# Deeper software pipeline for the routed-expert tile loop: four-slot rings, shared PSUM banks, and later transposes, down projections and stores

A Trainium2 kernel in raw Bass, reviewed for correctness before it was run.

## The reference

~~~python
import numpy as np
import jax
import jax.numpy as jnp
def _softmax(x, axis=-1):
    return jax.nn.softmax(x, axis=axis)
def _gelu(x):
    return jax.nn.gelu(x, approximate=True)
def _silu(x):
    return jax.nn.silu(x)
def _sigmoid(x):
    return jax.nn.sigmoid(x)
def _layernorm(x, axis=-1, eps=1e-05):
    m = jnp.mean(x, axis=axis, keepdims=True)
    v = jnp.var(x, axis=axis, keepdims=True)
    return (x - m) / jnp.sqrt(v + eps)
def _scatter_add(tgt, idx, src, axis=0):
    return tgt.at[idx].add(src)
def _segment_sum(src, seg, n):
    return jax.ops.segment_sum(src, seg, n)
kernel_name = 'mk_adaln_d1_jaxref_r4_9c84b6'
def setup_inputs(seed: int=0):
    np.random.seed(seed)
    _w = jnp.asarray
    def _L0_attn_setup():
        import jax, jax.numpy as jnp
        import numpy as np
        ROPE_THETA = 10000.0
        def rope(t, rot_dim):
            S = t.shape[-2]
            half = rot_dim // 2
            inv_freq = 1.0 / ROPE_THETA ** (jnp.arange(0, rot_dim, 2, dtype=jnp.float32) / rot_dim)
            freqs = jnp.arange(S, dtype=jnp.float32)[:, None] * inv_freq[None, :]
            freqs = jnp.repeat(freqs, 2, axis=-1)
            cos, sin = (jnp.cos(freqs), jnp.sin(freqs))
            t_rot, t_pass = (t[..., :rot_dim], t[..., rot_dim:])
            x = t_rot.reshape(*t_rot.shape[:-1], half, 2)
            rh = jnp.stack([-x[..., 1], x[..., 0]], axis=-1).reshape(t_rot.shape)
            t_rot = t_rot * cos + rh * sin
            return jnp.concatenate([t_rot, t_pass], axis=-1)
        def feature_map(x):
            norm = jnp.sqrt(jnp.sum(x * x, axis=-1, keepdims=True))
            return x / jnp.maximum(norm, 1e-12)
        key = jax.random.key(seed)
        kx, kwi, kwo = jax.random.split(key, 3)
        B, S, D = (8, 1024, 512)
        scale = 0.02
        return {'X': jax.random.normal(kx, (B, S, D), dtype=jnp.float32), 'W_in': jax.random.normal(kwi, (3 * D, D), dtype=jnp.float32) * scale, 'b_in': jnp.zeros((3 * D,), dtype=jnp.float32), 'W_out': jax.random.normal(kwo, (D, D), dtype=jnp.float32) * scale, 'b_out': jnp.zeros((D,), dtype=jnp.float32)}
    _L0_attn_in = _L0_attn_setup()
    def _L0_ffn_setup():
        import jax, jax.numpy as jnp
        import numpy as np
        H = 512
        E = 64
        I = 128
        SI = 128
        TOP_K = 8
        B, T = (2, 128)
        key = jax.random.key(seed)
        ks = jax.random.split(key, 8)
        s = 0.02
        return {'h': jax.random.normal(ks[0], (B, T, H), jnp.float32), 'gate_w': jax.random.normal(ks[1], (E, H), jnp.float32) * s, 'gu_w': jax.random.normal(ks[2], (E, 2 * I, H), jnp.float32) * s, 'dp_w': jax.random.normal(ks[3], (E, H, I), jnp.float32) * s, 'sh_gate_w': jax.random.normal(ks[4], (SI, H), jnp.float32) * s, 'sh_up_w': jax.random.normal(ks[5], (SI, H), jnp.float32) * s, 'sh_down_w': jax.random.normal(ks[6], (H, SI), jnp.float32) * s, 'sh_gate1_w': jax.random.normal(ks[7], (1, H), jnp.float32) * s}
    _L0_ffn_in = _L0_ffn_setup()
    _L0_c = _w((lambda *s: np.random.randn(*s).astype(np.float32) * 0.05)(4, 512))
    _L0_wmod = _w((lambda *s: np.random.randn(*s).astype(np.float32) * 0.05)(512, 6 * 512) * 512 ** (-0.5))
    _d = {'L0_attn_X': _L0_attn_in['X'], 'L0_attn_W_in': _L0_attn_in['W_in'], 'L0_attn_b_in': _L0_attn_in['b_in'], 'L0_attn_W_out': _L0_attn_in['W_out'], 'L0_attn_b_out': _L0_attn_in['b_out'], 'L0_ffn_gate_w': _L0_ffn_in['gate_w'], 'L0_ffn_gu_w': _L0_ffn_in['gu_w'], 'L0_ffn_dp_w': _L0_ffn_in['dp_w'], 'L0_ffn_sh_gate_w': _L0_ffn_in['sh_gate_w'], 'L0_ffn_sh_up_w': _L0_ffn_in['sh_up_w'], 'L0_ffn_sh_down_w': _L0_ffn_in['sh_down_w'], 'L0_ffn_sh_gate1_w': _L0_ffn_in['sh_gate1_w'], 'L0_c': _L0_c, 'L0_wmod': _L0_wmod}
    _x0 = _d['L0_attn_X']
    _d['L0_attn_X'] = jax.random.normal(jax.random.fold_in(jax.random.key(seed), 1), (4, 512, 512), dtype=_x0.dtype)
    del _x0
    return _d
def reference(L0_attn_X, L0_attn_W_in, L0_attn_b_in, L0_attn_W_out, L0_attn_b_out, L0_ffn_gate_w, L0_ffn_gu_w, L0_ffn_dp_w, L0_ffn_sh_gate_w, L0_ffn_sh_up_w, L0_ffn_sh_down_w, L0_ffn_sh_gate1_w, L0_c, L0_wmod):
    def _L0_attn_ref(X, W_in, b_in, W_out, b_out):
        import jax, jax.numpy as jnp
        import numpy as np
        ROPE_THETA = 10000.0
        def rope(t, rot_dim):
            S = t.shape[-2]
            half = rot_dim // 2
            inv_freq = 1.0 / ROPE_THETA ** (jnp.arange(0, rot_dim, 2, dtype=jnp.float32) / rot_dim)
            freqs = jnp.arange(S, dtype=jnp.float32)[:, None] * inv_freq[None, :]
            freqs = jnp.repeat(freqs, 2, axis=-1)
            cos, sin = (jnp.cos(freqs), jnp.sin(freqs))
            t_rot, t_pass = (t[..., :rot_dim], t[..., rot_dim:])
            x = t_rot.reshape(*t_rot.shape[:-1], half, 2)
            rh = jnp.stack([-x[..., 1], x[..., 0]], axis=-1).reshape(t_rot.shape)
            t_rot = t_rot * cos + rh * sin
            return jnp.concatenate([t_rot, t_pass], axis=-1)
        def feature_map(x):
            norm = jnp.sqrt(jnp.sum(x * x, axis=-1, keepdims=True))
            return x / jnp.maximum(norm, 1e-12)
        D = X.shape[-1]
        QKV = jnp.einsum('bsd,ed->bse', X, W_in) + b_in
        Q, K, V = jnp.split(QKV, 3, axis=-1)
        rot_dim = D // 2
        Q = rope(Q, rot_dim)
        K = rope(K, rot_dim)
        A = jnp.sum(feature_map(K) * V, axis=-2)
        Y = A[:, None, :] * Q
        Y = jnp.einsum('bsd,ed->bse', Y, W_out) + b_out
        return Y + X
    def _L0_ffn_ref(h, gate_w, gu_w, dp_w, sh_gate_w, sh_up_w, sh_down_w, sh_gate1_w):
        import jax, jax.numpy as jnp
        import numpy as np
        H = 512
        E = 64
        I = 128
        SI = 128
        TOP_K = 8
        B, T = (2, 128)
        Bb, Tt, Hh = h.shape
        x = h.reshape(Bb * Tt, Hh)
        N = x.shape[0]
        logits = x @ gate_w.T
        topv, topi = jax.lax.top_k(logits, TOP_K)
        rw = jax.nn.softmax(topv.astype(jnp.float32), axis=-1).astype(x.dtype)
        W = jnp.zeros((N, E), x.dtype).at[jnp.arange(N)[:, None], topi].set(rw)
        gu = jnp.einsum('nh,eih->nei', x, gu_w)
        gate, up = (gu[..., :I], gu[..., I:])
        inter = jax.nn.silu(gate) * up
        inter_w = inter * W[:, :, None]
        out = jnp.einsum('nei,ehi->nh', inter_w, dp_w)
        sh_inter = jax.nn.silu(x @ sh_gate_w.T) * (x @ sh_up_w.T)
        sh_out = sh_inter @ sh_down_w.T
        sh_g = jax.nn.sigmoid(x @ sh_gate1_w.T)
        out = out + sh_g * sh_out
        return out.reshape(Bb, Tt, Hh)
    x = L0_attn_X
    mod = (_silu(L0_c) @ L0_wmod).reshape(L0_c.shape[0], 6, 1, -1)
    sa, ca, ga, sb, cb, gb = (mod[:, 0], mod[:, 1], mod[:, 2], mod[:, 3], mod[:, 4], mod[:, 5])
    ga = (2 * (ga >= 0) - 1) * jnp.maximum(jnp.abs(ga), 0.25)
    gb = (2 * (gb >= 0) - 1) * jnp.maximum(jnp.abs(gb), 0.25)
    h = _layernorm(x, axis=-1) * (1 + ca) + sa
    x = x + ga * _L0_attn_ref(h, L0_attn_W_in, L0_attn_b_in, L0_attn_W_out, L0_attn_b_out)
    h = _layernorm(x, axis=-1) * (1 + cb) + sb
    x = x + gb * _L0_ffn_ref(h, L0_ffn_gate_w, L0_ffn_gu_w, L0_ffn_dp_w, L0_ffn_sh_gate_w, L0_ffn_sh_up_w, L0_ffn_sh_down_w, L0_ffn_sh_gate1_w)
    return x
_drawn_inputs = setup_inputs
def setup_inputs(seed=0):
    import zlib
    import numpy as np
    out = dict(_drawn_inputs(seed))
    spreads = {'L0_attn_b_in': (0.0, 0.312), 'L0_attn_b_out': (0.0, 0.35)}
    factors = {'L0_ffn_gate_w': 8.0,
     'L0_ffn_gu_w': 8.0,
     'L0_ffn_dp_w': 8.0,
     'L0_ffn_sh_gate_w': 8.0,
     'L0_ffn_sh_up_w': 8.0,
     'L0_ffn_sh_down_w': 8.0,
     'L0_ffn_sh_gate1_w': 8.0}
    for name, (base, spread) in spreads.items():
        noise = np.random.default_rng([zlib.crc32(name.encode()), seed]).standard_normal(out[name].shape)
        drawn = base * np.exp(spread * noise) if base else spread * noise
        out[name] = jnp.asarray(drawn.astype(out[name].dtype))
    for name, factor in factors.items():
        out[name] = (out[name] * factor).astype(out[name].dtype)
    return out
~~~

## The kernel before

This version passed the check below.

Parts that the change does not touch are left out, as marked.

~~~python
from contextlib import ExitStack
import numpy as np
import concourse.bass as bass
from concourse import mybir
ALU = mybir.AluOpType
ACT = mybir.ActivationFunctionType
F32 = mybir.dt.float32
BF16 = mybir.dt.bfloat16
I32 = mybir.dt.int32
U32 = mybir.dt.uint32
P = 128
BATCH = 4
SEQ = 512
D = 512
KC = D // P
TPB = SEQ // P
TOKENS = BATCH * SEQ
TILES = TOKENS // P
ROT = D // 2
HALF = ROT // 2
EXPERTS = 64
TOPK = 8
INNER = 128
EV = EXPERTS + 1
GU = 2 * INNER
WROW = KC * GU + D
WSLOTS = 4
SLOT_COLS = TOKENS // P
PAIRS = TOKENS * TOPK
XW = D + EXPERTS
EXPERT_TILES = TOKENS * TOPK // P + EXPERTS
PLAN = EXPERT_TILES + 8
ROUND = 8
AHEAD = 7
YBUFS = 4
ROUNDS = EXPERT_TILES // ROUND
assert AHEAD <= ROUND == PLAN - EXPERT_TILES
DUMMY_COL = EV * SLOT_COLS
BACK = 5
SOON = 2
FIRST_SUMS = 2 * BACK
EARLY = 2
LATE = TOPK - EARLY
BY_PE = 4
NMOD = 6
LN_EPS = 1e-5
NEG = -3.0e38
ROOT_GUESS = 1.8348545e-20
C_ID, C_TRI, C_TRI65, C_FLAT = 0, 128, 256, 256 + EV
CONSTS = C_FLAT + PLAN
PICKS = [(7, 6, 5), (4, 3), (2, 1), (0,)]
PARTS = [(1, 4), (4, 6), (6, 8), (8, 27), (27, 46), (46, EXPERTS + 1)]
PART_OF_TILE = [0, 0, 0, 1, 1, 2, 2, 5]
# ... lines 54 to 60 left out
def build(nc, x_in, w_in, b_col, b_row, w_out, b_out, gates, experts, c_t, w_mod, tables, rope_rows,
          rope_cols, out):
    slots = nc.dram_tensor("slot_table", [P * EXPERTS * SLOT_COLS, 1], I32)
    h2_rows = nc.dram_tensor("h2_rows", [TOKENS, XW], F32)
    y_rows = nc.dram_tensor("y_rows", [PAIRS, D], F32)
    h2t_kept = nc.dram_tensor("h2t_kept", [P, KC * SEQ], F32)
    mod_rows = nc.dram_tensor("mod_rows", [BATCH, NMOD * D], F32)
    ctx = ExitStack()
    with ctx:
        def sb(name, shape, dt=F32):
            return ctx.enter_context(nc.sbuf_tensor(name, shape, dt))
        def sem(name):
            return ctx.enter_context(nc.semaphore(name))
        x = sb("x", [P, TILES * D])
        front = sb("front", [P, KC * NMOD * D])
        region = [front[:, i * KC * D:(i + 1) * KC * D] for i in range(NMOD)]
        wmod = [region[i].rearrange("p (k d) -> p k d", k=KC) for i in (0, 3, 4, 1, 2, 5)]
        hT = region[0].rearrange("p (k s) -> p k s", k=KC)
        qT = region[1].rearrange("p (k s) -> p k s", k=KC)
        woa = region[2].rearrange("p (k s) -> p k s", k=KC)
        kv = region[3].rearrange("p (i d) -> p i d", i=TPB)
        kb, vb, rope_t, res_t = (region[4][:, i * D:(i + 1) * D] for i in range(4))
        rope_q = [region[5][:, D:2 * D], region[5][:, 2 * D:3 * D]]
        shared_w = sb("shared_w", [P, WROW])
        shared_act = sb("shared_act", [P, SEQ])
        shared_inter = sb("shared_inter", [P, SEQ])
        square_junk = shared_act[:, :]
        wqkv = sb("wqkv", [P, KC * 3 * D])
        win = wqkv[:, :].rearrange("p (k e) -> p k e", k=KC)
        down_w = [region[5][:, 3 * D:4 * D]]
        wo = sb("wo", [P, KC, D])
        kcos = sb("kcos", [P, TPB, ROT])
# ... lines 93 to 104 left out
        const = sb("const", [P, CONSTS])
        ident = const[:, C_ID:C_ID + P]
        tri_bf = sb("tri_bf", [P, P], BF16)
        ones_bf = sb("ones_bf", [P, P], BF16)
# ... lines 109 to 111 left out
        pair = sb("pair", [P, TILES, TOPK], I32)
        first_row = sb("first_row", [P, EXPERTS], I32)
        bqc = sb("bqc", [P, KC])
        cT = sb("cT", [P, KC * BATCH])
# ... lines 116 to 134 left out
        ntop = sb("ntop", [P, TPB])
        replaced = sb("replaced", [P, TPB, EXPERTS])
        mask = sb("mask", [P, TPB, EV], BF16)
        seen = sb("seen", [P, TPB + 1, EV], BF16)
        etop = sb("etop", [P, TPB, EXPERTS])
        wtok = sb("wtok", [P, TPB, EXPERTS])
        esum = sb("esum", [P, TPB])
        esh = sb("esh", [P, TPB])
        rsum = sb("rsum", [P, TPB])
        sh1 = sb("sh1", [P, TPB])
        gate_sh = sb("gate_sh", [P, TILES])
        rank_i = sb("rank_i", [P, TPB, EXPERTS], I32)
        rank_c = sb("rank_c", [P, TPB, EXPERTS], I32)
        key = sb("key", [P, TPB, EXPERTS])
        ktop = sb("ktop", [P, TILES, TOPK])
        spot = sb("spot", [P, TPB, TOPK], I32)
        spot_p = sb("spot_p", [P, TPB, TOPK], I32)
        spot_c = sb("spot_c", [P, TPB, TOPK], I32)
        place = [sb(f"place{i}", [P, TPB, TOPK], I32) for i in range(2)]
        arow = region[5][:, 0:D]
        count_f = sb("count_f", [EV, 1])
        count_i = sb("count_i", [EV, 1], I32)
# ... lines 157 to 159 left out
        cum = sb("cum", [EV, 1])
        past = sb("past", [EV, PLAN])
        plan_f = sb("plan_f", [1, 2, PLAN])
        plan = sb("plan", [1, 2, PLAN], I32)
        cum_i = sb("cum_i", [1, EV], I32)
        rounds_f = sb("rounds_f", [1, 1])
        rounds_i = sb("rounds_i", [1, 1], I32)
        xg = [front[:, i * XW:(i + 1) * XW] for i in range(ROUND)]
        gid = sb("gid", [P, ROUND], I32)
        sid = sb("sid", [P, ROUND], I32)
        wgt = sb("wgt", [P, ROUND])
        xT = [h2T[:, i, :].rearrange("p (k t) -> p k t", k=KC) for i in range(4)]
        act, inter, iT = ([region[5][:, (2 * j + i) * P:(2 * j + i + 1) * P] for i in range(2)] for j in range(3))
        yb = [region[4][:, i * D:(i + 1) * D] for i in range(YBUFS)]
        back_at = [((0, 1, 2), (9, 10, 11)), ((3, 4, 5), (12, 13, 14)), ((6, 7, 8), (23, 24, 25)),
                   ((16, 17, 18), (26, 27, 28)), ((20, 21, 22), (29, 30, 31))]
        back_half = [[(wqkv if h[0] >= 20 else front)[:, (h[0] % 20) * D:(h[0] % 20 + LATE // 2) * D]
                      .rearrange("p (k d) -> p k d", k=LATE // 2) for h in halves] for halves in back_at]
        back = [[half[:, k, :] for half in halves for k in range(LATE // 2)] for halves in back_half]
        early = ([wo[:, i, :] for i in range(4)] + [xn[:, i, :] for i in range(4)] + [h2[:, i, :] for i in range(4)]
                 + [rows_a[:, i, :] for i in range(3)] + [rows_b[:, i, :] for i in range(2)] + [bias_kv[:, i, :] for i in range(2)]
                 + [r[:, 2 * i:2 * i + 2, :].rearrange("p a c -> p (a c)") for r in (kcos, ksin) for i in range(2)]
                 + [qcos[:, :], qsin[:, :], shared_act[:, :], shared_inter[:, :]]
                 + [shared_w[:, i * D:(i + 1) * D] for i in range(3)] + [region[5][:, i * D:(i + 1) * D] for i in (2, 3)])
        early = [early[k * TILES:(k + 1) * TILES] for k in range(EARLY)]
        assert all(len(e) == TILES for e in early)
        modr = [h2[0:BATCH, 0:3, :], h2T[0:BATCH, 0:3, :]]
        bout_r = h2[0:BATCH, 3, :]
        first = [h2T[0:BATCH, 3, :], shared_inter[0:BATCH, :]]
        mod_t = [shared_w[0:BATCH, i * D:(i + 1) * D] for i in range(3)]
        bank = [ctx.enter_context(nc.psum_tensor(f"bank{i}", [P, 512], F32)) for i in range(8)]
        sum_bank = [bank[i] for i in (0, 1, 2, 3, 6)]
        QUAD = P // TPB
        mod_bank = [bank[m][0:BATCH, :] for m in (0, 1, 4)] + [bank[6][q * QUAD:q * QUAD + BATCH, :] for q in (2, 1, 0)]
        s_const = sem("s_const")
        s_cT = sem("s_cT")
        s_small = sem("s_small")
        s_wmod_part = [sem(f"s_wmod0_{k}") for k in range(KC)]
        s_wmod = [sem(f"s_wmod{i}") for i in range(NMOD)]
        s_x0 = sem("s_x0")
        s_x1 = sem("s_x1")
        s_xrest = sem("s_xrest")
        s_win = [sem("s_win_q"), sem("s_win_k"), sem("s_win_v")]
        s_att = sem("s_att")
        s_late = sem("s_late")
        s_modw = sem("s_modw")
        s_rows_a = sem("s_rows_a")
# ... lines 207 to 259 left out
        s_shd = sem("s_shd")
        s_sht = sem("s_sht")
        s_dw = sem("s_dw")
        s_h2 = sem("s_h2")
# ... lines 264 to 320 left out
        FIRST_TURN = (3, 5, 6, 7)
        LAST = BATCH - 1
        KEPT, HELD = 1, 2
# ... lines 324 to 328 left out
        HT = TPB // 2
# ... lines 330 to 340 left out
        def _(sp):
# ... lines 342 to 385 left out
            sp.wait_ge(s_fill, 3)
            sp.dma_start(slots[:, :].rearrange("(p c) w -> p (c w)", p=P), tbl[:, 0:EXPERTS * SLOT_COLS]).then_inc(s_prefill, 16)
            def next_rows_a(b):
                sp.wait_ge(s_woa, KC * b)
# ... lines 390 to 408 left out
            def load_w(e):
                slot = (e & (WSLOTS - 1)) * WROW
                sp.dma_start(wqkv[:, bass.ds(slot, WROW)], experts[bass.ds(e, 1)].rearrange("o p w -> (o p) w")).then_inc(s_w, 16)
            def load_table(i):
                a, b = PARTS[i]
# ... lines 414 to 436 left out
            def next_w(e):
                done = sp.value_load(cum_i[0:1, bass.ds(e - WSLOTS, 1)], min_val=1, max_val=EXPERT_TILES)
                sp.wait_ge(s_d, done)
                apart(sp)
                sp.wait_ge(s_w, 16 * e - 16)
# ... lines 442 to 463 left out
            for g in range(3, BACK):
                done = sp.value_load(cum_i[0:1, EXPERTS - BACK + g:EXPERTS - BACK + g + 1], min_val=1, max_val=EXPERT_TILES)
                sp.wait_ge(s_d, done)
                apart(sp)
                read_back(g, 1)
            def refill_second(g):
                sp.wait_ge(s_row3, g - BACK + 1)
                sp.wait_ge(s_pre, g - BACK + 1)
                read_back(g, 1)
            sp.wait_ge(s_w, 16 * EXPERTS)
            for g in range(BACK, BACK + SOON):
                refill_second(g)
            used = rounds_used(sp)
            for landed in s_sc:
                sp.wait_ge(landed, used * (16 * ROUND // YBUFS))
            apart(sp)
            for g in range(BACK):
# ... lines 481 to 493 left out
        def _(pool):
            pool.iota(tbl[:, :], pattern=[[0, DUMMY_COL + 1]], base=PAIRS, channel_multiplier=0).then_inc(s_fill, 1)
            pool.iota(pair[:, :, :], pattern=[[P * TOPK, TILES], [1, TOPK]], base=0, channel_multiplier=TOPK).then_inc(s_fill, 1)
            pool.iota(first_row[:, :], pattern=[[TOKENS, EXPERTS]], base=0, channel_multiplier=0).then_inc(s_fill, 1)
            def put_pair(b, i, k, done):
                pool.indirect_dma_start(
                    out=slots[:, :], out_offset=bass.IndirectOffsetOnAxis(ap=place[b % 2][:, i, k:k + 1], axis=0),
                    in_=pair[:, b * TPB + i, k:k + 1], in_offset=None).then_inc(done, 16)
            def scatter(b, first, last):
# ... lines 503 to 505 left out
            def scatter_picks(i, tiles):
                for k in PICKS[i]:
                    for n in tiles:
                        put_pair(LAST, n, k, s_scat_last[i])
            def landed(b, n):
                pool.wait_ge(s_scat[b % 2], 16 * (TOPK * TPB * (b // 2) + n))
            pool.wait_ge(s_prefill, 16)
            pool.wait_ge(s_fill, 3)
            for b in range(BATCH - 1):
                for n in range(0, TOPK * TPB, TOPK):
                    scatter(b, n, n + TOPK)
                    landed(b, n + TOPK)
            pool.wait_ge(s_place, LAST + 1)
            scatter_picks(0, range(HT))
            pool.wait_ge(s_place, LAST + 2)
            scatter_picks(0, range(HT, TPB))
            scatter_picks(1, range(TPB))
            def gather(t, s):
                if not (isinstance(t, int) and t < ROUND):
                    pool.wait_ge(s_T, t - ROUND + 1)
                    pool.wait_ge(s_wgt, t - ROUND + 1)
                apart(pool)
                pool.indirect_dma_start(
                    out=xg[s], out_offset=None, in_=h2_rows[:, :],
                    in_offset=bass.IndirectOffsetOnAxis(ap=gid[:, s:s + 1], axis=0),
                    bounds_check=TOKENS - 1, oob_is_err=False).then_inc(s_xg[s], 16)
            def put_rows(t, s):
                pool.wait_ge(s_sid, t + 1)
                pool.wait_ge(s_y, t + 1)
                apart(pool)
                pool.indirect_dma_start(
                    out=y_rows[:, :], out_offset=bass.IndirectOffsetOnAxis(ap=sid[:, s:s + 1], axis=0),
                    in_=yb[s % YBUFS], in_offset=None, bounds_check=PAIRS - 1,
                    oob_is_err=False).then_inc(s_sc[s % YBUFS], 16)
# ... lines 540 to 548 left out
            first_gathers(range(0, 3))
            pool.wait_ge(s_scat_last[0], 16 * TPB * len(PICKS[0]))
            scatter_picks(2, range(TPB))
            first_gathers(range(3, 5))
            pool.wait_ge(s_scat_last[1], 16 * TPB * len(PICKS[1]))
            scatter_picks(3, range(TPB))
            first_gathers(range(5, AHEAD))
            def round_pool(r):
                for s in range(ROUND):
                    for n in ([AHEAD, AHEAD + 1] if s == 0 else [s + AHEAD + 1] if s + 1 < ROUND else []):
                        pool.wait_ge(s_gid, r * ROUND + n + 1)
                        gather(r * ROUND + n, n % ROUND)
                    put_rows(r * ROUND + s, s)
            round_pool(0)
            used = rounds_used(pool)
            with pool.Fori(1, ROUNDS) as r:
                with pool.If(r < used):
                    round_pool(r)
            for n in range(AHEAD):
                pool.wait_ge(s_xg[n], used * 16 + 16)
            for k in range(EARLY):
                pool.wait_ge(s_early[k], 16 * TILES)
            for g in range(FIRST_SUMS, TILES):
                pool.tensor_tensor(early[0][g], early[0][g], early[1][g], ALU.add).then_inc(s_pool_sum, 1)
        @block.scalar
        def _(sc):
            sc.wait_ge(s_cT, 16)
            sc.activation(silu_c[:, :], cT[:, :], ACT.Silu).then_inc(s_silu, 1)
            def norm1(b):
                sc.wait_ge(s_mv, b + 1)
                if b:
# ... lines 580 to 584 left out
            def turned_h(b, part=range(KC)):
# ... lines 586 to 588 left out
                for c in part:
                    sc.wait_ge(s_tpA, KC * b + c + 1)
                    at = c * BATCH + b
                    sc.activation(hT[:, c, :], bank[c % 2 if b else FIRST_TURN[c]][:, :], ACT.Identity, bias=firstc[:, at:at + 1],
                                  scale=firstc[:, KC * BATCH + at:KC * BATCH + at + 1]).then_inc(s_hT, 1)
            def key_norms(b, tiles=range(TPB)):
                for i in tiles:
                    sc.wait_ge(s_kro, TPB * b + i + 1)
                    if i == 0 and b:
                        sc.wait_ge(s_rn, b)
                    if i == 0 and b == 2:
                        sc.wait_ge(s_shi, 1)
                    if i or b:
                        sc.wait_ge(s_ksq, TPB * b + i)
                    sc.activation(square_junk, kb, ACT.Square, accum_out=ksq[:, i:i + 1]).then_inc(s_ksq, 1)
            def take_q(b, part=range(KC)):
                if b:
                    sc.wait_ge(s_o, TPB * b)
                else:
                    sc.wait_ge(s_small, 32)
                for c in part:
# ... lines 610 to 619 left out
            def turned_h2(b, part=range(KC)):
                if b == HELD:
                    sc.wait_ge(s_kept, 16)
                elif b:
                    sc.wait_ge(s_shg, b)
                else:
                    sc.wait_ge(s_modw, 32)
                for c in part:
# ... lines 628 to 656 left out
            def shared_silu(b):
                sc.wait_ge(s_shg, b + 1)
                if b == KEPT:
                    sc.wait_ge(s_shi, 1)
                sc.wait_ge(s_ksq, TPB * (2 if b == 0 else BATCH))
                sc.activation(act_of[b], bank[gate_banks[b]][:, :], ACT.Silu).then_inc(s_shs, 1)
            norm1(0)
            turned_h(0)
# ... lines 665 to 669 left out
            for b in range(BATCH):
                if b + 1 < BATCH:
# ... lines 672 to 681 left out
                    take_q(b + 1, range(3, KC))
                else:
                    norm2_half(b, 0)
                    turned_h2_half(b, 0)
# ... lines 686 to 691 left out
                    shared_silu(0)
                if b + 2 < BATCH:
                    turned_h(b + 2, range(2, KC))
            for b in range(1, BATCH):
                shared_silu(b)
            def take_x(t, s):
                sc.wait_ge(s_T, t + 1)
                if not (isinstance(t, int) and t < 4):
                    sc.wait_ge(s_G, t - 3)
                sc.activation(h2T[:, s % 4, :], bank[s % 2][:, :], ACT.Copy).then_inc(s_xT, 1)
            def silu(t, s):
                sc.wait_ge(s_G, t + 1)
                if not (isinstance(t, int) and t < 2):
                    sc.wait_ge(s_in, t - 1)
                sc.activation(act[s % 2], bank[2 + s % 2][:, 0:INNER], ACT.Silu).then_inc(s_sl, 1)
            def own_pairs(t, r, s):
                col = sc.value_load(plan[0:1, 0, bass.ds(t, 1)], min_val=0, max_val=DUMMY_COL)
                if not (isinstance(t, int) and t < ROUND):
                    sc.wait_ge(s_in, t - ROUND + 1)
                    sc.wait_ge(s_sc[s % YBUFS], 16 * (ROUND // YBUFS) * r + 16 * (s // YBUFS - 1))
                e = ((col >> (SLOT_COLS.bit_length() - 1)) + (EXPERTS - 1)) & (EXPERTS - 1)
                sc.activation(wgt[:, s:s + 1], xg[s][:, bass.ds(e + D, 1)], ACT.Copy).then_inc(s_wgt, 1)
                sc.activation(sid[:, s:s + 1], tbl[:, bass.ds(col, 1)], ACT.Copy).then_inc(s_sid, 1)
            def round_act(r):
                for s in range(ROUND):
                    take_x(r * ROUND + s + 2, s + 2)
                    if not isinstance(r, int):
                        pass
                    elif s + 1 < ROUND:
                        sc.wait_ge(s_tbl[PART_OF_TILE[s]], 16)
                    else:
                        for i in range(3, len(PARTS)):
                            sc.wait_ge(s_tbl[i], 16)
                    own_pairs(r * ROUND + s, r, s)
                    silu(r * ROUND + s, s)
            take_x(0, 0)
            take_x(1, 1)
            sc.wait_ge(s_plan, 2)
            round_act(0)
            used = rounds_used(sc)
            with sc.Fori(1, ROUNDS) as r:
                with sc.If(r < used):
                    round_act(r)
        @block.vector
        def _(ve):
# ... lines 737 to 746 left out
            def one_over_root(t, n, to, last, cols=slice(0, TPB)):
# ... lines 748 to 750 left out
                for i in range(3):
                    step(t, ve.scalar_tensor_tensor(out=corr[:, n, cols], in0=to, scalar=-0.5, in1=to, op0=ALU.mult, op1=ALU.mult))
                    step(t, ve.tensor_tensor(corr[:, n, cols], corr[:, n, cols], var[:, n, cols], ALU.mult))
                    done = ve.scalar_tensor_tensor(out=to, in0=corr[:, n, cols], scalar=1.5, in1=to, op0=ALU.add, op1=ALU.mult)
                    if last is None or i < 2:
                        step(t, done)
                    else:
                        done.then_inc(last, 1)
            def stats1(b):
# ... lines 760 to 814 left out
            VA = TPB * 6 + 11
            VQ = 4 + 1
# ... lines 817 to 878 left out
            VD = 5 + TPB
# ... lines 880 to 916 left out
            VB = 3 * TPB + 12
# ... lines 918 to 983 left out
            VC = 3 + 3 * TPB
# ... lines 985 to 1011 left out
            def scale_down(b):
                ve.wait_ge(s_rows_g, 16 * BATCH)
                ve.wait_ge(s_shw, 16)
                ve.tensor_tensor(down_w[b], shared_w[:, KC * GU:WROW], rows_g[:, b, :], ALU.mult).then_inc(s_dw, 1)
            def shared_sum(b, tiles=range(TPB)):
                for i in tiles:
                    g = b * TPB + i
                    ve.wait_ge(s_shd, g + 1)
                    ve.scalar_tensor_tensor(out=x_at(g), in0=bank[down_banks[b][i]][:, :], scalar=gate_sh[:, g:g + 1],
                                            in1=x_at(g), op0=ALU.mult, op1=ALU.add).then_inc(s_sht, 1)
            def tokens(t, n):
                col = ve.value_load(plan[0:1, 0, bass.ds(t, 1)], min_val=0, max_val=DUMMY_COL)
# ... lines 1024 to 1049 left out
            for b in range(BATCH):
                if b + 1 < BATCH:
# ... lines 1052 to 1073 left out
                    if b == 0:
                        shared_inner(0)
                        scale_down(0)
                else:
                    tb, tc, td = Tally(s_vb, VB * b), Tally(s_vc, VC * b), Tally(s_vd, VD * b)
                    scale_down(1)
# ... lines 1080 to 1116 left out
                    ve.wait_ge(s_plan, 2)
                    first_tokens(range(0, 3))
                    shared_inner(HELD)
                    shared_sum(KEPT)
                    first_tokens(range(3, 5))
                    shared_inner(LAST)
                    shared_sum(HELD)
                    shared_sum(LAST)
                    ve.wait_ge(s_sht, TILES)
            def gated(t, s):
                ve.wait_ge(s_wgt, t + 1)
                ve.wait_ge(s_sl, t + 1)
                if not (isinstance(t, int) and t < 2):
                    ve.wait_ge(s_I, t - 1)
                ve.scalar_tensor_tensor(out=inter[s % 2], in0=bank[2 + s % 2][:, INNER:GU],
                                        scalar=wgt[:, s:s + 1], in1=act[s % 2],
                                        op0=ALU.mult, op1=ALU.mult).then_inc(s_in, 1)
            def take_y(t, r, s):
                ve.wait_ge(s_d, t + 1)
                if not (isinstance(t, int) and t < YBUFS):
                    ve.wait_ge(s_sc[s % YBUFS], 16 * (ROUND // YBUFS) * r + 16 * (s // YBUFS))
                ve.tensor_copy(yb[s % YBUFS], bank[4 + s % 2][:, :]).then_inc(s_y, 1)
            def take_inter(t, s):
                ve.wait_ge(s_I, t + 1)
                if not (isinstance(t, int) and t < 2):
                    ve.wait_ge(s_d, t - 1)
                ve.tensor_copy(iT[s % 2], bank[6 + s % 2][:, 0:P]).then_inc(s_iT, 1)
            LISTS = [(), (5,), (6,), (7, 8), (9, 10), (11, 12), (13,), (14,)]
            def first_lists(s):
                for n in LISTS[s]:
                    if n < AHEAD:
                        first_tokens([n])
                    else:
                        if n == AHEAD:
                            for i in range(3, len(PARTS)):
                                ve.wait_ge(s_tbl[i], 16)
                        tokens(n, n % ROUND)
            def round_ve(r):
                for s in range(ROUND):
                    t = r * ROUND + s
                    if isinstance(r, int):
                        first_lists(s)
                    else:
                        tokens(t + AHEAD, (s + AHEAD) % ROUND)
                    if not (isinstance(t, int) and t < 1):
                        take_inter(t - 1, (s - 1) % 2)
                    gated(t, s)
                    if not (isinstance(t, int) and t < 2):
                        take_y(t - 2, r if s >= 2 else r - 1, (s - 2) % ROUND)
            round_ve(0)
            used = rounds_used(ve)
            with ve.Fori(1, ROUNDS) as r:
                with ve.If(r < used):
                    round_ve(r)
            take_inter(used * ROUND - 1, ROUND - 1)
            take_y(used * ROUND - 2, used - 1, ROUND - 2)
            take_y(used * ROUND - 1, used - 1, ROUND - 1)
            tf = Tally(s_fm)
            def late_pair(g, into):
                part = back[g % BACK]
                ve.wait_ge(s_fl[g % BACK][1], 16 * (g // BACK + 1))
                step(tf, ve.tensor_tensor(part[4], part[4], part[5], ALU.add))
                ve.tensor_tensor(into[g], into[g], part[4], ALU.add).then_inc(s_pre, 1)
            def early_pair(g):
                ve.tensor_tensor(early[0][g], early[0][g], early[1][g], ALU.add).then_inc(s_esum, 1)
            for k in range(EARLY):
                ve.wait_ge(s_early[k], 16 * TILES)
            for g in range(BACK):
                late_pair(g, early[1])
# ... lines 1186 to 1188 left out
            for g in range(TILES):
                if g < FIRST_SUMS:
                    ve.wait_ge(s_esum, g + 1)
                else:
                    ve.wait_ge(s_pool_sum, g - FIRST_SUMS + 1)
                if g >= BACK:
# ... lines 1195 to 1201 left out
        def _(pe):
# ... lines 1203 to 1225 left out
            for c in range(KC):
                for i in range(TPB):
                    if c == 0:
                        pe.wait_ge(s_xn, i + 1)
                    mm = pe.transpose(bank[FIRST_TURN[c]][:, i * P:(i + 1) * P], xn[:, i, c * P:(c + 1) * P], ident)
                mm.then_inc(s_tpA, 1)
            pe.wait_ge(s_first, 1)
            for m in range(2):
                for c in range(KC):
                    at = (m * KC + c) * BATCH
                    mm = pe.transpose(bank[2][:, at:at + BATCH], first[m][:, c * P:(c + 1) * P], ident[0:BATCH, 0:BATCH])
            mm.then_inc(s_modT, 1)
            modulate(2)
            def turn_h(b, part=range(KC)):
                for c in part:
                    if c < 2 and b >= 2:
                        pe.wait_ge(s_h2T, KC * (b - 1))
                    if c < 2 and b:
                        pe.wait_ge(s_hT, KC * b)
                    if c >= 2:
# ... lines 1246 to 1251 left out
            def keys_values(b, *groups):
                pe.wait_ge(s_hT, KC * (b + 1))
                if b >= 2:
                    pe.wait_ge(s_sht, TPB)
                for i, j in groups or [(i, j) for i in range(TPB) for j in range(2)]:
                    if i or b:
# ... lines 1258 to 1343 left out
            def shared_gate_up(b, halves=range(2)):
# ... lines 1345 to 1349 left out
                if b == HELD:
                    pe.wait_ge(s_or, TPB * BATCH)
                pe.wait_ge(s_kvr, 2 * TPB * (2 if b == 0 else BATCH))
                if b == KEPT:
                    pe.wait_ge(s_sht, TPB)
                for j in halves:
                    for k in range(KC):
# ... lines 1357 to 1361 left out
            def shared_down(b, tiles=range(TPB)):
                pe.wait_ge(s_shi, b + 1)
                pe.wait_ge(s_dw, b + 1)
                for i in tiles:
                    if b == 0 and i >= 2:
                        pe.wait_ge(s_sht, i - 1)
                    if b == KEPT and i == 2:
                        pe.wait_ge(s_plan, 2)
                    if b == HELD and i >= 2:
                        pe.wait_ge(s_sht, TPB * KEPT + i - 1)
                    if b == LAST and i >= 2:
                        pe.wait_ge(s_sht, TPB * HELD + i - 1)
                    if b == LAST and i < 2:
                        pe.wait_ge(s_sht, TPB * KEPT + i + 3)
                    pe.matmul(bank[down_banks[b][i]][:, :], inter_of[b][:, i * P:(i + 1) * P], down_w[b],
                              start=True, stop=True).then_inc(s_shd, 1)
# ... lines 1378 to 1397 left out
            for m in range(2):
                for c in range(KC):
                    at = (m * KC + c) * BATCH
                    mm = pe.transpose(bank[0][:, at:at + BATCH], modr[1][:, m, c * P:(c + 1) * P], ident[0:BATCH, 0:BATCH])
            mm.then_inc(s_modT, 1)
            turn_sums(0)
# ... lines 1404 to 1407 left out
            for b in range(BATCH):
                for i in range(TPB):
                    project(b, i)
                    if i == 0 and b + 1 < BATCH:
                        turn_h(b + 1, range(2, KC))
                    if b == 1:
                        shared_down(0, range(i, i + 1))
                if b == LAST:
                    turn_h2_half(b, 0)
                    score_half(b, 0)
# ... lines 1418 to 1420 left out
                    rank(b, range(HT, TPB))
                else:
                    keys_values(b + 1, (0, 0), (0, 1), (1, 0))
                    turn_h2(b, range(0, 2))
# ... lines 1425 to 1452 left out
            shared_down(KEPT)
            shared_gate_up(LAST)
            shared_down(HELD)
            shared_down(LAST)
            def turn(t, r, s):
                pe.wait_ge(s_xg[s], 16 * (r + 1))
                if not (isinstance(t, int) and t < 2):
                    pe.wait_ge(s_xT, t - 1)
                for k in range(KC):
                    mm = pe.transpose(bank[s % 2][:, k * P:(k + 1) * P], xg[s][:, k * P:(k + 1) * P], ident)
                mm.then_inc(s_T, 1)
            def gate_up(t, s, w):
                for k in range(KC):
                    mm = pe.matmul(bank[2 + s % 2][:, 0:GU], xT[s % 4][:, k, :], wqkv[:, bass.ds(w + k * GU, GU)],
                                   start=(k == 0), stop=(k == KC - 1))
                mm.then_inc(s_G, 1)
            def down(t, s, w):
                pe.wait_ge(s_iT, t + 1)
                if not (isinstance(t, int) and t < 2):
                    pe.wait_ge(s_y, t - 1)
                pe.matmul(bank[4 + s % 2][:, :], iT[s % 2], wqkv[:, bass.ds(w + KC * GU, D)],
                          start=True, stop=True).then_inc(s_d, 1)
            def turn_inter(t, s):
                pe.wait_ge(s_in, t + 1)
                if not (isinstance(t, int) and t < 2):
                    pe.wait_ge(s_iT, t - 1)
                pe.transpose(bank[6 + s % 2][:, 0:P], inter[s % 2], ident).then_inc(s_I, 1)
            kept = [pe.alloc_register(n) for n in ("pe_last_but_one_at", "pe_last_at", "pe_next_at", "pe_next_loads")]
            def expert_of(t):
                e = pe.value_load(plan[0:1, 1, bass.ds(t, 1)], min_val=1, max_val=EXPERTS)
                return (e & (WSLOTS - 1)) * WROW, e * 16
            def round_pe(r):
                again = not isinstance(r, int)
                w, loaded = {}, {}
                if again:
                    for i in range(3):
                        w[i - 2] = pe.snap(kept[i], min_val=0, max_val=(WSLOTS - 1) * WROW)
                    loaded[0] = pe.snap(kept[3], min_val=16, max_val=16 * EXPERTS)
                else:
                    w[0], loaded[0] = expert_of(r * ROUND)
                for s in range(ROUND):
                    t = r * ROUND + s
                    turn(t + 2, r + (s + 2) // ROUND, (s + 2) % ROUND)
                    pe.wait_ge(s_w, loaded[s])
                    pe.wait_ge(s_xT, t + 1)
                    if not again and s == 0:
                        pe.wait_ge(s_sht, TPB * (HELD + 1))
                    gate_up(t, s, w[s])
                    w[s + 1], loaded[s + 1] = expert_of(t + 1)
                    if not again and s == 1:
                        pe.wait_ge(s_sht, TILES)
                    if again or t >= 1:
                        turn_inter(t - 1, (s - 1) % 2)
                    if again or t >= 2:
                        down(t - 2, (s - 2) % 2, w[s - 2])
                for i in range(3):
                    pe.reg_mov(kept[i], w[ROUND - 2 + i])
                pe.reg_mov(kept[3], loaded[ROUND])
            pe.wait_ge(s_plan, 2)
            pe.wait_ge(s_shi, BATCH)
            turn(0, 0, 0)
            turn(1, 0, 1)
            round_pe(0)
            used = rounds_used(pe)
            with pe.Fori(1, ROUNDS) as r:
                with pe.If(r < used):
                    round_pe(r)
            end = used * ROUND
            turn_inter(end - 1, 1)
            for n in range(2):
                down(end - 2 + n, n, pe.snap(kept[n], min_val=0, max_val=(WSLOTS - 1) * WROW))
            def late_row(g, k):
                pe.wait_ge(s_fl[g % BACK][k // (LATE // 2)], 16 * (g // BACK + 1))
                return pe.matmul(sum_bank[g % BACK][:, :], ident, back[g % BACK][k], start=(k == BY_PE - 1), stop=(k == BY_PE - 2))
            pe.wait_ge(s_xT, end + 2)
            apart(pe)
            for g in range(BACK):
                late_row(g, BY_PE - 1).then_inc(s_row3, 1)
            for g in range(TILES):
                if g >= BACK:
                    pe.wait_ge(s_fo, g - BACK + 1)
                    late_row(g, BY_PE - 1).then_inc(s_row3, 1)
                for k in range(BY_PE - 2):
                    late_row(g, k)
                late_row(g, BY_PE - 2).then_inc(s_ft, 1)
def _constants():
    c = np.zeros((P, CONSTS), np.float32)
# ... lines 1540 to 1551 left out
def _layout(i):
# ... lines 1553 to 1560 left out
    gu = np.concatenate([np.concatenate([g["L0_ffn_sh_gate_w"], g["L0_ffn_sh_up_w"]])[None], g["L0_ffn_gu_w"]])
    gu = gu.transpose(0, 2, 1).reshape(EV, KC, P, GU).transpose(0, 2, 1, 3).reshape(EV, P, KC * GU)
    dp = np.concatenate([g["L0_ffn_sh_down_w"][None], g["L0_ffn_dp_w"]]).transpose(0, 2, 1)
    experts = np.ascontiguousarray(np.concatenate([gu, dp], 2))
# ... lines 1565 to 1573 left out
def kernel(**inputs):
# ... lines 1575 to 1578 left out
    for name, a in _layout(inputs).items():
        arrays[f"in_{name}"] = a
        args.append(nc.dram_tensor(f"in_{name}", a.shape, mybir.dt.from_np(a.dtype), kind="ExternalInput").ap())
    out = nc.dram_tensor("out_dram", (TOKENS, D), F32, kind="ExternalOutput").ap()
# ... lines 1583 to 1586 left out
~~~

## The change

The change lengthens the distance between the stages of an expert tile, so that the tensor engine waits less often for the vector and scalar engines. The activation, gated product and transposed product each get a ring of four slots. Banks 2, 3, 6 and 7 each hold one tile's gate/up result and, beside it, that tile's transposed product. The transpose now runs two steps behind gate/up, the down projection four, and the scatter of the result rows two steps behind the pool's own step, with matching epilogues and carried weight offsets.

~~~diff
--- before.py
+++ after.py
@@ -32,8 +32,14 @@
 PLAN = EXPERT_TILES + 8
 ROUND = 8
 AHEAD = 7
 YBUFS = 4
+RING = 4
+TURN_AHEAD = 2
+FIRST_TURNS = [(n + TURN_AHEAD,) for n in range(ROUND)]
+INTER_BACK = 2
+STORE_BACK = 2
+DOWN_BACK = 4
 ROUNDS = EXPERT_TILES // ROUND
 assert AHEAD <= ROUND == PLAN - EXPERT_TILES
 DUMMY_COL = EV * SLOT_COLS
 BACK = 5
@@ -168,9 +174,10 @@
         gid = sb("gid", [P, ROUND], I32)
         sid = sb("sid", [P, ROUND], I32)
         wgt = sb("wgt", [P, ROUND])
         xT = [h2T[:, i, :].rearrange("p (k t) -> p k t", k=KC) for i in range(4)]
-        act, inter, iT = ([region[5][:, (2 * j + i) * P:(2 * j + i + 1) * P] for i in range(2)] for j in range(3))
+        act = [region[3][:, 3 * D + i * P:3 * D + (i + 1) * P] for i in range(RING)]
+        inter, iT = ([region[5][:, (RING * j + i) * P:(RING * j + i + 1) * P] for i in range(RING)] for j in range(2))
         yb = [region[4][:, i * D:(i + 1) * D] for i in range(YBUFS)]
         back_at = [((0, 1, 2), (9, 10, 11)), ((3, 4, 5), (12, 13, 14)), ((6, 7, 8), (23, 24, 25)),
                    ((16, 17, 18), (26, 27, 28)), ((20, 21, 22), (29, 30, 31))]
         back_half = [[(wqkv if h[0] >= 20 else front)[:, (h[0] % 20) * D:(h[0] % 20 + LATE // 2) * D]
@@ -190,8 +197,11 @@
         bank = [ctx.enter_context(nc.psum_tensor(f"bank{i}", [P, 512], F32)) for i in range(8)]
         sum_bank = [bank[i] for i in (0, 1, 2, 3, 6)]
         QUAD = P // TPB
         mod_bank = [bank[m][0:BATCH, :] for m in (0, 1, 4)] + [bank[6][q * QUAD:q * QUAD + BATCH, :] for q in (2, 1, 0)]
+        tile_bank = [bank[i] for i in (2, 3, 6, 7)]
+        gu_bank = [b[:, 0:GU] for b in tile_bank]
+        inter_bank = [b[:, GU:GU + P] for b in tile_bank]
         s_const = sem("s_const")
         s_cT = sem("s_cT")
         s_small = sem("s_small")
         s_wmod_part = [sem(f"s_wmod0_{k}") for k in range(KC)]
@@ -557,14 +567,17 @@
                 for s in range(ROUND):
                     for n in ([AHEAD, AHEAD + 1] if s == 0 else [s + AHEAD + 1] if s + 1 < ROUND else []):
                         pool.wait_ge(s_gid, r * ROUND + n + 1)
                         gather(r * ROUND + n, n % ROUND)
-                    put_rows(r * ROUND + s, s)
+                    if not isinstance(r, int) or s >= STORE_BACK:
+                        put_rows(r * ROUND + s - STORE_BACK, (s - STORE_BACK) % ROUND)
             round_pool(0)
             used = rounds_used(pool)
             with pool.Fori(1, ROUNDS) as r:
                 with pool.If(r < used):
                     round_pool(r)
+            for n in range(STORE_BACK):
+                put_rows(used * ROUND - STORE_BACK + n, ROUND - STORE_BACK + n)
             for n in range(AHEAD):
                 pool.wait_ge(s_xg[n], used * 16 + 16)
             for k in range(EARLY):
                 pool.wait_ge(s_early[k], 16 * TILES)
@@ -700,11 +713,11 @@
                     sc.wait_ge(s_G, t - 3)
                 sc.activation(h2T[:, s % 4, :], bank[s % 2][:, :], ACT.Copy).then_inc(s_xT, 1)
             def silu(t, s):
                 sc.wait_ge(s_G, t + 1)
-                if not (isinstance(t, int) and t < 2):
-                    sc.wait_ge(s_in, t - 1)
-                sc.activation(act[s % 2], bank[2 + s % 2][:, 0:INNER], ACT.Silu).then_inc(s_sl, 1)
+                if not (isinstance(t, int) and t < RING):
+                    sc.wait_ge(s_in, t - RING + 1)
+                sc.activation(act[s % RING], gu_bank[s % RING][:, 0:INNER], ACT.Silu).then_inc(s_sl, 1)
             def own_pairs(t, r, s):
                 col = sc.value_load(plan[0:1, 0, bass.ds(t, 1)], min_val=0, max_val=DUMMY_COL)
                 if not (isinstance(t, int) and t < ROUND):
                     sc.wait_ge(s_in, t - ROUND + 1)
@@ -713,9 +726,10 @@
                 sc.activation(wgt[:, s:s + 1], xg[s][:, bass.ds(e + D, 1)], ACT.Copy).then_inc(s_wgt, 1)
                 sc.activation(sid[:, s:s + 1], tbl[:, bass.ds(col, 1)], ACT.Copy).then_inc(s_sid, 1)
             def round_act(r):
                 for s in range(ROUND):
-                    take_x(r * ROUND + s + 2, s + 2)
+                    for n in FIRST_TURNS[s] if isinstance(r, int) else [s + TURN_AHEAD]:
+                        take_x(r * ROUND + n, n)
                     if not isinstance(r, int):
                         pass
                     elif s + 1 < ROUND:
                         sc.wait_ge(s_tbl[PART_OF_TILE[s]], 16)
@@ -1125,23 +1139,23 @@
                     ve.wait_ge(s_sht, TILES)
             def gated(t, s):
                 ve.wait_ge(s_wgt, t + 1)
                 ve.wait_ge(s_sl, t + 1)
-                if not (isinstance(t, int) and t < 2):
-                    ve.wait_ge(s_I, t - 1)
-                ve.scalar_tensor_tensor(out=inter[s % 2], in0=bank[2 + s % 2][:, INNER:GU],
-                                        scalar=wgt[:, s:s + 1], in1=act[s % 2],
+                if not (isinstance(t, int) and t < RING):
+                    ve.wait_ge(s_I, t - RING + 1)
+                ve.scalar_tensor_tensor(out=inter[s % RING], in0=gu_bank[s % RING][:, INNER:GU],
+                                        scalar=wgt[:, s:s + 1], in1=act[s % RING],
                                         op0=ALU.mult, op1=ALU.mult).then_inc(s_in, 1)
             def take_y(t, r, s):
                 ve.wait_ge(s_d, t + 1)
                 if not (isinstance(t, int) and t < YBUFS):
                     ve.wait_ge(s_sc[s % YBUFS], 16 * (ROUND // YBUFS) * r + 16 * (s // YBUFS))
                 ve.tensor_copy(yb[s % YBUFS], bank[4 + s % 2][:, :]).then_inc(s_y, 1)
             def take_inter(t, s):
                 ve.wait_ge(s_I, t + 1)
-                if not (isinstance(t, int) and t < 2):
-                    ve.wait_ge(s_d, t - 1)
-                ve.tensor_copy(iT[s % 2], bank[6 + s % 2][:, 0:P]).then_inc(s_iT, 1)
+                if not (isinstance(t, int) and t < RING):
+                    ve.wait_ge(s_d, t - RING + 1)
+                ve.tensor_copy(iT[s % RING], inter_bank[s % RING]).then_inc(s_iT, 1)
             LISTS = [(), (5,), (6,), (7, 8), (9, 10), (11, 12), (13,), (14,)]
             def first_lists(s):
                 for n in LISTS[s]:
                     if n < AHEAD:
@@ -1157,21 +1171,22 @@
                     if isinstance(r, int):
                         first_lists(s)
                     else:
                         tokens(t + AHEAD, (s + AHEAD) % ROUND)
-                    if not (isinstance(t, int) and t < 1):
-                        take_inter(t - 1, (s - 1) % 2)
+                    if not (isinstance(t, int) and t < INTER_BACK):
+                        take_inter(t - INTER_BACK, (s - INTER_BACK) % ROUND)
                     gated(t, s)
-                    if not (isinstance(t, int) and t < 2):
-                        take_y(t - 2, r if s >= 2 else r - 1, (s - 2) % ROUND)
+                    if not (isinstance(t, int) and t < DOWN_BACK):
+                        take_y(t - DOWN_BACK, r if s >= DOWN_BACK else r - 1, (s - DOWN_BACK) % ROUND)
             round_ve(0)
             used = rounds_used(ve)
             with ve.Fori(1, ROUNDS) as r:
                 with ve.If(r < used):
                     round_ve(r)
-            take_inter(used * ROUND - 1, ROUND - 1)
-            take_y(used * ROUND - 2, used - 1, ROUND - 2)
-            take_y(used * ROUND - 1, used - 1, ROUND - 1)
+            for n in range(DOWN_BACK):
+                if n < INTER_BACK:
+                    take_inter(used * ROUND - INTER_BACK + n, ROUND - INTER_BACK + n)
+                take_y(used * ROUND - DOWN_BACK + n, used - 1, ROUND - DOWN_BACK + n)
             tf = Tally(s_fm)
             def late_pair(g, into):
                 part = back[g % BACK]
                 ve.wait_ge(s_fl[g % BACK][1], 16 * (g // BACK + 1))
@@ -1461,54 +1476,58 @@
                 for k in range(KC):
                     mm = pe.transpose(bank[s % 2][:, k * P:(k + 1) * P], xg[s][:, k * P:(k + 1) * P], ident)
                 mm.then_inc(s_T, 1)
             def gate_up(t, s, w):
+                if not (isinstance(t, int) and t < RING):
+                    pe.wait_ge(s_iT, t - RING + 1)
                 for k in range(KC):
-                    mm = pe.matmul(bank[2 + s % 2][:, 0:GU], xT[s % 4][:, k, :], wqkv[:, bass.ds(w + k * GU, GU)],
+                    mm = pe.matmul(gu_bank[s % RING], xT[s % 4][:, k, :], wqkv[:, bass.ds(w + k * GU, GU)],
                                    start=(k == 0), stop=(k == KC - 1))
                 mm.then_inc(s_G, 1)
             def down(t, s, w):
                 pe.wait_ge(s_iT, t + 1)
                 if not (isinstance(t, int) and t < 2):
                     pe.wait_ge(s_y, t - 1)
-                pe.matmul(bank[4 + s % 2][:, :], iT[s % 2], wqkv[:, bass.ds(w + KC * GU, D)],
+                pe.matmul(bank[4 + s % 2][:, :], iT[s % RING], wqkv[:, bass.ds(w + KC * GU, D)],
                           start=True, stop=True).then_inc(s_d, 1)
             def turn_inter(t, s):
                 pe.wait_ge(s_in, t + 1)
-                if not (isinstance(t, int) and t < 2):
-                    pe.wait_ge(s_iT, t - 1)
-                pe.transpose(bank[6 + s % 2][:, 0:P], inter[s % 2], ident).then_inc(s_I, 1)
-            kept = [pe.alloc_register(n) for n in ("pe_last_but_one_at", "pe_last_at", "pe_next_at", "pe_next_loads")]
+                pe.transpose(inter_bank[s % RING], inter[s % RING], ident).then_inc(s_I, 1)
+            kept = [pe.alloc_register(f"pe_at_{DOWN_BACK - n}_back") for n in range(DOWN_BACK + 1)]
+            kept_loads = pe.alloc_register("pe_next_loads")
             def expert_of(t):
                 e = pe.value_load(plan[0:1, 1, bass.ds(t, 1)], min_val=1, max_val=EXPERTS)
                 return (e & (WSLOTS - 1)) * WROW, e * 16
             def round_pe(r):
                 again = not isinstance(r, int)
                 w, loaded = {}, {}
                 if again:
-                    for i in range(3):
-                        w[i - 2] = pe.snap(kept[i], min_val=0, max_val=(WSLOTS - 1) * WROW)
-                    loaded[0] = pe.snap(kept[3], min_val=16, max_val=16 * EXPERTS)
+                    for i in range(DOWN_BACK + 1):
+                        w[i - DOWN_BACK] = pe.snap(kept[i], min_val=0, max_val=(WSLOTS - 1) * WROW)
+                    loaded[0] = pe.snap(kept_loads, min_val=16, max_val=16 * EXPERTS)
                 else:
                     w[0], loaded[0] = expert_of(r * ROUND)
                 for s in range(ROUND):
                     t = r * ROUND + s
-                    turn(t + 2, r + (s + 2) // ROUND, (s + 2) % ROUND)
+                    for n in [s + TURN_AHEAD] if again else FIRST_TURNS[s]:
+                        turn(r * ROUND + n, r + n // ROUND, n % ROUND)
                     pe.wait_ge(s_w, loaded[s])
                     pe.wait_ge(s_xT, t + 1)
                     if not again and s == 0:
                         pe.wait_ge(s_sht, TPB * (HELD + 1))
+                    if not again and s in (2, 3):
+                        pe.wait_ge(s_sht, TPB * LAST + s - 1)
                     gate_up(t, s, w[s])
                     w[s + 1], loaded[s + 1] = expert_of(t + 1)
-                    if not again and s == 1:
+                    if again or t >= INTER_BACK:
+                        turn_inter(t - INTER_BACK, (s - INTER_BACK) % ROUND)
+                    if not again and t == DOWN_BACK:
                         pe.wait_ge(s_sht, TILES)
-                    if again or t >= 1:
-                        turn_inter(t - 1, (s - 1) % 2)
-                    if again or t >= 2:
-                        down(t - 2, (s - 2) % 2, w[s - 2])
-                for i in range(3):
-                    pe.reg_mov(kept[i], w[ROUND - 2 + i])
-                pe.reg_mov(kept[3], loaded[ROUND])
+                    if again or t >= DOWN_BACK:
+                        down(t - DOWN_BACK, (s - DOWN_BACK) % ROUND, w[s - DOWN_BACK])
+                for i in range(DOWN_BACK + 1):
+                    pe.reg_mov(kept[i], w[ROUND - DOWN_BACK + i])
+                pe.reg_mov(kept_loads, loaded[ROUND])
             pe.wait_ge(s_plan, 2)
             pe.wait_ge(s_shi, BATCH)
             turn(0, 0, 0)
             turn(1, 0, 1)
@@ -1517,15 +1536,16 @@
             with pe.Fori(1, ROUNDS) as r:
                 with pe.If(r < used):
                     round_pe(r)
             end = used * ROUND
-            turn_inter(end - 1, 1)
-            for n in range(2):
-                down(end - 2 + n, n, pe.snap(kept[n], min_val=0, max_val=(WSLOTS - 1) * WROW))
+            for n in range(DOWN_BACK):
+                if n < INTER_BACK:
+                    turn_inter(end - INTER_BACK + n, ROUND - INTER_BACK + n)
+                down(end - DOWN_BACK + n, ROUND - DOWN_BACK + n, pe.snap(kept[n], min_val=0, max_val=(WSLOTS - 1) * WROW))
             def late_row(g, k):
                 pe.wait_ge(s_fl[g % BACK][k // (LATE // 2)], 16 * (g // BACK + 1))
                 return pe.matmul(sum_bank[g % BACK][:, :], ident, back[g % BACK][k], start=(k == BY_PE - 1), stop=(k == BY_PE - 2))
-            pe.wait_ge(s_xT, end + 2)
+            pe.wait_ge(s_xT, end + TURN_AHEAD)
             apart(pe)
             for g in range(BACK):
                 late_row(g, BY_PE - 1).then_inc(s_row3, 1)
             for g in range(TILES):
~~~

## The check

The check is the build for the chip, then a run in the instruction-level simulator with its race detector on. The run must end, and the outputs must be finite and agree with the reference within bounds. The ways it can end:

A. it passes
B. a data race: two accesses to the same memory (SBUF, PSUM or DRAM) that nothing orders, a PSUM bank conflict among them
C. a semaphore race: a wait that different increments can meet, or an increment or clear that is not ordered with a wait and can change what the wait sees
D. deadlock or hang: instructions wait on each other for ever, whether the build finds the cycle, the simulator stops, or the run times out
E. NaN or inf turns up in an output or on the way
F. wrong values: finite, but they differ from the reference by more than the check allows
G. a read of memory that was never written or still holds another tile's data, or an access out of bounds
H. the build refuses the kernel: no space, an operand or instruction that the hardware rules do not allow, or a check of the builder such as low-precision accumulation
I. the chip stops the program with an error

## The review, before the run

**Shared PSUM banks.** `gu_bank` takes columns 0:256 and `inter_bank` columns 256:384 of the same bank. The Trainium skill's PSUM page says that a starting matmul clears written-bits over the whole bank, and that two engines may not be in one bank and quadrant together.
- `gate_up(t)` waits `s_iT >= t-3`, so `take_inter(t-4)` has left the bank. PE's own earlier `turn_inter(t-4)` waited for `gated(t-4)`, which followed `silu(t-4)`.
- `turn_inter(t)` waits `s_in >= t+1`, so both readers of the gate/up half are done. Its dropped `s_iT` wait is covered by the one in `gate_up(t)`.
- The four accumulating matmuls are issued together, with no start flag between them in that bank.

**Rings.**
- `act`: `silu(t)` waits `s_in >= t-3`. Safe.
- `inter`: `gated(t)` waits `s_I >= t-3`. Safe.
- `iT`: `take_inter(t)` waits `s_d >= t-3`. Safe.
- Banks 4 and 5 keep parity and the wait `s_y >= t-1`.
- `yb`: for `s < 4`, `take_y` asks for 16·(2(r-1)+1), which is exactly tile t-4 landed.
- `sid`: reuse still waits for tile t-8 to land.

**New addresses.** `act` is front block 15. `xg` ends at 8·576 = 4608, which is block 9. The read-back blocks are 0–14 and 16–18, and `yb` is 16–19, so block 15 is free. It was part of `kv`; the first `silu` waits `s_G >= 1`, after PE's earlier work. `inter` and `iT` fill blocks 20 and 21; `early` takes only 22 and 23 of that region.

**Progress.** PE step t needs VE work only through step t-2: `take_inter(t-4)`, `gated(t-2)` and `take_y(t-6)`. VE step t needs PE step t. Pool step t ends with `put_rows(t-2)`, which needs VE step t+2. That VE step needs gathers that the pool issued several steps earlier. Round 0 also moves: `turn(7)` needs `tokens(7)` at VE step 3, which needs PE step 2.

**Weights.** Before `gate_up(t)`, PE has issued downs through t-5, so `s_d` reaches t-4. Loading expert e needs `s_d >= cum[e-4]`, so three consecutive experts must supply at least four tiles. The average is 256 pairs per expert, about two or three tiles each, giving six or more. Three consecutive one-tile experts would hang, but these inputs should not produce that.

**Epilogues.** `kept[0..4]` hold w[4]..w[8], so the four final downs get the right offsets. Transposes end-2 and end-1 precede the downs that need them. The pool issues its last two stores before its closing waits, so each scatter semaphore reaches 32·used. `down(end-1)` waits for the last `take_inter`, so banks 2, 3 and 6 are free for the final sums.

**Least trusted place.** In round 0, `gate_up(2)` enters bank 6 after only `s_sht >= 13`, that is, after the first shared tile of the last batch. `down_banks` is not shown.
- `turn(0)` and `turn(1)` use banks 0 and 1 with no `s_sht` wait, and the old code entered 2 and 3 after 12. The last batch must therefore use 4–7.
- The waits in `shared_down` show that its tiles 0 and 1 reuse batch 1's tiles 2 and 3, and its tiles 2 and 3 reuse batch 2's tiles 0 and 1.
- The order 6, 7, 4, 5 makes 13 right. Any order that does not put tile 0 in bank 6 would leave the first gate/up there unordered with VE's read.
- Bank 7 is safe anyway, because `turn_inter(0)` has by then waited for `gated(0)`, which follows all 16 sums. Bank 4 has the full wait.

The waits name individual tiles, which suggests they were taken from the table. Smaller doubts are the two extra carried registers on PE and unseen landing waits in SP's weight loop. Arithmetic is unchanged.

A 82%, B 7%, C 1%, D 4%, E 1%, F 2%, G 1%, H 2%, I 0%.

Forecast: A

## The result

The version passed the check. It also gave the right result on a Trainium2 chip.

## Which parts matter

Each of these was run through the same check:

- the change without its part at lines 561 to 706 (from `put_rows(r * ROUND + s, s)`) of the kernel before: failed with a data race ("PsumBankConflict: PSUM bank conflict (core 0): Activation READ(bank2) and the earlier PE WRITE(bank2) both use PSUM bank 2, partitions 0-31, and nothing orders them: the earlier instruction is PE instruction #638 and engine Activation is only synchronized with PE instructions through #637. Two engines may not access one 2048-byte PSUM bank within the same 32-partition quadrant at the same time, reads included and whether or not their bytes overlap (here partitions 0-127 on PE and 0-127 on Activation): the bank is one single-ported RAM per partition and t")
- the change without its part at lines 717 to 1143 (from `take_x(r * ROUND + s + 2, s + 2)`) of the kernel before: failed with a data race ("PsumBankConflict: PSUM bank conflict (core 0): DVE READ(bank6) and the earlier Activation READ(bank6) both use PSUM bank 6, partitions 0-31, and nothing orders them: the earlier instruction is Activation instruction #139 and engine DVE is only synchronized with Activation instructions through #135. Two engines may not access one 2048-byte PSUM bank within the same 32-partition quadrant at the same time, reads included and whether or not their bytes overlap (here partitions 0-127 on Activation and 0-127 on DVE): the bank is one single-ported RAM per parti")

## Why

**One bank, two uses.** Columns 0:256 of banks 2, 3, 6 and 7 hold a tile's gate/up result, and columns 256:384 hold its transposed product. Three engines enter each bank in the order `gate_up`, `silu`, `gated`, `turn_inter`, `take_inter`.
- `silu` waits on `s_G`, and `gated` waits on `s_sl`.
- `turn_inter` waits `pe.wait_ge(s_in, t + 1)`, so both readers of the gate/up half have left.
- `take_inter` waits on `s_I`.
- The next user is held by `pe.wait_ge(s_iT, t - RING + 1)` in `gate_up`, which means `take_inter(t-4)` is done.

That last wait replaces the one removed from `turn_inter`. Without it, the next gate/up would have no direct wait on the vector engine's last read of the bank (not run).

**The two runs with parts left out.** Each left some readers on the old banks, and the check stopped at a bank conflict.
- The first put `silu` back on `bank[2 + s % 2]`, along with the old pool order. `gate_up(2)` writes bank 6, but the old `silu(2)` reads bank 2. Its `s_G` wait orders it only through `gate_up(2)`. The next matrix instruction in PE step 2 is `turn_inter(0)`, which writes bank 2. The report's #637 and #638 fit this.
- The second put `gated` and `take_inter` back. The old `take_inter(0)`, at VE step 2, reads bank 6. VE had last waited for `silu(1)`. ACT then runs `take_x(4)`, two copies in `own_pairs(2)`, and `silu(2)` on bank 6. That makes four instructions, as from #135 to #139.

Tying the instruction numbers to these trips is a reading of the code, but both counts agree. The `FIRST_TURNS` loop, part of which was also reverted, gives the same trips as before, since it holds `(n + TURN_AHEAD,)`.

**Rings.** `act`, `inter` and `iT` have four slots, and each writer waits for the reader of tile t-4. For the shared banks, a ring of two with these lags would be too short: `gate_up(t)` would wait for `take_inter(t-2)`, which needs `turn_inter(t-2)`, issued after `gate_up(t)` in the same PE step (not run).

**Entry from the shared expert.** `gate_up(2)` enters bank 6 after `s_sht >= 13`. This wait carries weight, since nothing earlier on PE covers all sixteen sums. The pass shows that it suffices, although `down_banks` is not printed. The later waits for 14 and `TILES` are implied: `turn_inter(0)` in step 2 waits for `gated(0)`, which VE runs after all its sums.

**Carried weights and tail.** `kept` holds w[4] to w[8], read back as w[-4] to w[0]. The tail uses the first four. Keeping only three, w[6] to w[8], would leave the oldest two of the four pending downs without an offset (not run). `down(end-1)` waits for the last `take_inter`, so banks 2, 3 and 6 are free for the final sums. The pool issues its two delayed stores before its closing waits.

**Progress.** PE step t needs VE work only through step t-2, and VE step t needs PE step t. Pool step t stores tile t-2, which VE copies at step t+2. The gathers that step needs were issued earlier.

**Not settled.** No run isolates `STORE_BACK`, the `s_sht` numbers or any single ring wait. A condition on the data also got tighter. In PE step t, the `s_w` wait precedes `down(t - DOWN_BACK)`, so only tiles through t-5 have been projected. SP reloads a weight slot after `sp.wait_ge(s_d, done)`, read here as the tile count through expert e-4. Three consecutive experts must then fill at least four tiles. Before the change, two tiles were enough. If they filled three, PE would wait on the load, and the load would wait on a later `down`. The checked input did not do this, and a sparser routing was not run.

## On a chip

The kernel gave the right result on a Trainium2 chip, so the pass carried over for that run. The skill's PSUM page says that a bank collision on the chip raises an error with status 1004 and can corrupt reads or drop writes. Neither the simulator pass nor the chip run speaks for inputs whose routing gives some experts very few tiles; this rests on the code's weight waits.

## The review in hindsight

The forecast was right. The deciding step was following each shared bank from `gate_up` to `take_inter`, and noting that the removed `s_iT` wait in `turn_inter` "is covered by the one in `gate_up(t)`". The epilogue counts and the front-block map also hold.

The review picked the entry of `gate_up(2)` into bank 6 as the least trusted place and inferred the order 6, 7, 4, 5 from printed waits. The pass is consistent with that, though it proves only that the order there suffices.

One step is weaker than it looks: "The average is 256 pairs per expert, about two or three tiles each, giving six or more." An average does not bound the smallest three neighbouring experts, which is what the weight reload depends on. The review named the hang condition but set it aside on expectation; only the run closed it, for that input. It also did not say that the old lag needed just two tiles, so the change itself tightened the condition.

## What to carry to other kernels

When pipeline stages are spread further apart and two results share a PSUM bank, list every engine that enters the bank in order and find the wait for each handover, including the one back to the first writer. Move all readers in the same change: here either set of old readers left behind gave a bank conflict at once, even where two engines only read. Follow the bank and not the columns, as the skill's PSUM page says.
